# A change to a kernel

A Trainium2 kernel in raw Bass. Each change is traced through the code before it is run; then its result is given, and at the end why.

## The inputs

From the reference program:

~~~python
kernel_name = 'mk_xattn_seq_d2_seqx_r4_2b42ea'
~~~

The reference program's inputs, by name, type and shape:

~~~text
x: float32 [16, 256, 512]
ctx_2048: float32 [16, 256, 512]
mask_BxS2_bf1: bool [16, 256]
L0_xattn_ln1_w: float32 [512]
L0_xattn_ln1_b: float32 [512]
L0_xattn_ln2_w: float32 [512]
L0_xattn_ln2_b: float32 [512]
L0_xattn_maa_x: float32 [512]
L0_xattn_maa_w1: float32 [512, 160]
L0_xattn_maa_w2: float32 [5, 32, 512]
L0_xattn_maa_stack: float32 [5, 512]
L0_xattn_time_decay: float32 [512]
L0_xattn_decay_w1: float32 [512, 64]
L0_xattn_decay_w2: float32 [64, 512]
L0_xattn_faaaa: float32 [32, 16]
L0_xattn_Wr: float32 [512, 512]
L0_xattn_Wk: float32 [512, 512]
L0_xattn_Wv: float32 [512, 512]
L0_xattn_Wg: float32 [512, 512]
L0_xattn_Wo: float32 [512, 512]
L0_xattn_gn_w: float32 [512]
L0_xattn_gn_b: float32 [512]
L0_xattn_ffn_maa_k: float32 [512]
L0_xattn_ffn_maa_r: float32 [512]
L0_xattn_ffn_Wk: float32 [512, 512]
L0_xattn_ffn_Wr: float32 [512, 512]
L0_xattn_ffn_Wv: float32 [512, 512]
L1_xattn_ln1_w: float32 [512]
L1_xattn_ln1_b: float32 [512]
L1_xattn_q_w: float32 [512, 512]
L1_xattn_q_b: float32 [512]
L1_xattn_k_w: float32 [512, 512]
L1_xattn_k_b: float32 [512]
L1_xattn_v_w: float32 [512, 512]
L1_xattn_v_b: float32 [512]
L1_xattn_cproj_w: float32 [512, 512]
L1_xattn_cproj_b: float32 [512]
L1_xattn_ln2_w: float32 [512]
L1_xattn_ln2_b: float32 [512]
L1_xattn_fc_w: float32 [512, 2048]
L1_xattn_fc_b: float32 [2048]
L1_xattn_proj_w: float32 [2048, 512]
L1_xattn_proj_b: float32 [512]
~~~

## The kernel

This version passes the check below. Parts that the changes do not touch are left out, as marked.

~~~python
from contextlib import ExitStack
import concourse.bass as bass
from concourse import mybir
F32 = mybir.dt.float32
F32R = mybir.dt.float32r
U8 = mybir.dt.uint8
ALU = mybir.AluOpType
ACT = mybir.ActivationFunctionType
B, T, E = 16, 256, 512
EC = E // 128
TJ = T // 128
S = 16
MAA, NG, DEC = 32, 5, 64
# ... lines 14 to 22 left out
VB = ["ln1_w", "ln1_b", "q_b", "k_b"]
# ... lines 24 to 29 left out
        self.sem, self.names, self.per = sem, names, len(names)
    def count(self, b, name):
        return b * self.per + self.names.index(name) + 1
def later(b):
    return not isinstance(b, int) or b > 0
def build(nc, x, prev1, prev2, s0, ctxt, mask, vec_a, w_a, maa1, maa2, maa2b, dec1, dec2,
          vec_b, vec_m, w_b, fc_b, rows_b, ident, blocks, sel_in, sel_out, scratch, scratch2, out):
    ctx = ExitStack()
    with ctx:
        def sem(name):
            return ctx.enter_context(nc.semaphore(name))
# ... lines 41 to 45 left out
        idn = sb(ctx, "idn", [128, 128])
        vb = sb(ctx, "vb", [128, len(VB), EC])
        small = sb(ctx, "small", [128, 24])
        banks = [ctx.enter_context(nc.psum_tensor(f"bank{i}", [128, 512], F32)) for i in range(8)]
# ... lines 50 to 118 left out
        halves = ["a", "b"]
        cs = range(EC)
        X_PE = steps("X_PE", ["turn_a", "turn_b", "hid"] + [f"mix{g}{h}" for g in range(NG) for h in halves])
        X_ACT = steps("X_ACT", [f"xn{c}" for c in cs] + ["h1", "h2"])
        X_DVE = steps("X_DVE", ["stat", "mean", "norm", "prev", "shift"] + [f"xx{c}" for c in cs]
                      + [f"mix{g}{c}" for g in range(NG) for c in cs])
        X_POOL = steps("X_POOL", ["eps", "rstd"] + [f"x5{g}{h}" for g in range(NG) for h in halves])
        P_PE = steps("P_PE", ["dh"] + [f"{n}{c}" for c in cs for n in ("zk", "vr")])
        P_ACT = steps("P_ACT", ["dh"] + [f"{n}{c}" for c in cs for n in ("ez", "w", "k", "v", "vhi", "r")])
        P_DVE = steps("P_DVE", [f"vlo{c}" for c in cs])
# ... lines 129 to 134 left out
        elements = [(c, e) for c in cs for e in range(NE)]
# ... lines 136 to 142 left out
        S_POOL = steps("S_POOL", [n for c in cs for q in qs for n in (f"s0{c}{q}", f"rs{c}{q}")])
        S_ACT = steps("S_ACT", [n for c in cs for n in (f"att{c}", f"sq{c}")])
        N_PE = steps("N_PE", [f"var{h}" for h in halves])
        N_ACT = steps("N_ACT", [f"sd{h}" for h in halves])
        N_DVE = steps("N_DVE", [f"{n}{c}" for c in cs for n in ("rstd", "norm", "affine", "gate")])
        K_PE = steps("K_PE", ["wo0", "wo1", "turn_a", "turn_b"] + [f"fk{h}" for h in halves]
                     + ["fr0", "fr1", "fv0", "fv1"])
        K_ACT = steps("K_ACT", [f"xn{c}" for c in cs] + [f"{n}{h}" for h in halves for n in ("relu", "kk")]
                      + ["th0", "th1"])
        K_DVE = steps("K_DVE", ["x10", "x11", "stat", "mean", "norm", "prev", "shift", "xk", "xr"]
# ... lines 153 to 176 left out
        def x_pe1(pe, b):
            pe.wait_ge(X_DVE.sem, X_DVE.count(b, "norm"))
            for h in range(2):
# ... lines 180 to 185 left out
                for c in (2 * h, 2 * h + 1):
                    for j in range(TJ):
                        o = (c % 2) * T + j * 128
                        last = pe.transpose(XB[h][:, o:o + 128], x_t[:, j, c * 128:(c + 1) * 128], idn[:, :])
                last.then_inc(X_PE.sem, 1)
        def x_pe_hid(pe, b):
            pe.wait_ge(X_DVE.sem, X_DVE.count(b, "xx3"))
            pe.wait_ge(X_ACT.sem, X_ACT.count(b, "xn1"))
            for m, (o, n) in enumerate(((0, 128), (T, MAA))):
                for c in cs:
# ... lines 196 to 198 left out
        def x_pe2(pe, b, g):
            if g == 0:
                pe.wait_ge(X_ACT.sem, X_ACT.count(b, "h2"))
            for h in range(2):
                if g:
                    pe.wait_ge(X_DVE.sem, X_DVE.count(b, f"mix{g - 1}{2 * h + 1}"))
                for c in (2 * h, 2 * h + 1):
                    wt = m2[MAA * g:MAA * (g + 1), c * 128:(c + 1) * 128] if g < 4 else m2b[:, c * 128:(c + 1) * 128]
                    hid = h1[MAA * g:MAA * (g + 1), :] if g < 4 else h2[:, :]
                    last = pe.matmul(XB[h][:, (c % 2) * T:(c % 2 + 1) * T], wt, hid, start=True, stop=True)
                last.then_inc(X_PE.sem, 1)
        def x_act1(act, b):
# ... lines 211 to 214 left out
            for c in cs:
# ... lines 216 to 218 left out
        def x_act_hid(act, b):
            if later(b):
                act.wait_ge(X_PE.sem, X_PE.count(b - 1, f"mix{NG - 1}b"))
            act.wait_ge(X_PE.sem, X_PE.count(b, "hid"))
# ... lines 223 to 252 left out
        def x_dve_xx(dve, b):
# ... lines 254 to 256 left out
            for c in cs:
                dve.scalar_tensor_tensor(xx[:, c, :], sx[:, c, :], vcol("maa_x", c), xn[:, c, 1:T + 1],
                                         ALU.mult, ALU.add).then_inc(X_DVE.sem, 1)
        def x_dve2(dve, b, g):
# ... lines 261 to 266 left out
            for c in cs:
                if c % 2 == 0:
                    dve.wait_ge(X_PE.sem, X_PE.count(b, f"mix{g}{halves[c // 2]}"))
# ... lines 270 to 272 left out
        def x_pool1(pool, b):
            if later(b):
                pool.wait_ge(X_DVE.sem, X_DVE.count(b - 1, "norm"))
# ... lines 276 to 287 left out
        def project(pe, bank, half, wt, g, c):
            for i in cs:
# ... lines 290 to 292 left out
        def p_pe(pe, b, c):
            if c == 0:
# ... lines 295 to 297 left out
                for i in cs:
# ... lines 299 to 367 left out
        def g_act(act, b, h, u):
# ... lines 369 to 375 left out
            act.wait_ge(G_PE.sem, G_PE.count(b, f"g{halves[h]}"))
            act.activation(th[:, :, :], PB[h][:, :].rearrange("p (c t) -> p c t", c=2), ACT.Tanh, scale=0.5)\
               .then_inc(G_ACT.sem, 1)
        def g_dve(dve, b, h):
            if later(b):
                dve.wait_ge(N_DVE.sem, N_DVE.count(b - 1, f"gate{2 * h + 1}"))
            dve.wait_ge(G_ACT.sem, G_ACT.count(b, f"th{halves[h]}"))
# ... lines 383 to 495 left out
        def s_act(act, b, c, e):
            if e < BONUS:
                return
            if c == 0:
                if later(b):
                    act.wait_ge(K_PE.sem, K_PE.count(b - 1, "wo1"))
                if later(b):
                    act.wait_ge(N_DVE.sem, N_DVE.count(b - 1, f"norm{EC - 1}"))
# ... lines 504 to 520 left out
        def n_act(act, b, h):
            act.wait_ge(N_PE.sem, N_PE.count(b, f"var{halves[h]}"))
            act.activation(sq[:, 2 * h:2 * h + 2, :], KB[:, :].rearrange("p (c t) -> p c t", c=2), ACT.Sqrt,
                           bias=small[:, 0:1]).then_inc(N_ACT.sem, 1)
        def n_dve(dve, b, c):
            dve.wait_ge(N_ACT.sem, N_ACT.count(b, f"sd{halves[c // 2]}"))
# ... lines 527 to 529 left out
            dve.wait_ge(N_DVE.sem, N_DVE.count(b, f"norm{c}"))
# ... lines 531 to 547 left out
        def k_pe2(pe, b, h):
            if h:
                pe.wait_ge(K_ACT.sem, K_ACT.count(b, "xn1"))
            else:
                pe.wait_ge(K_DVE.sem, K_DVE.count(b, "norm"))
            for c in (2 * h, 2 * h + 1):
                for j in range(TJ):
                    o = (c % 2) * T + j * 128
                    last = pe.transpose(KB[:, o:o + 128], xl[:, j, c * 128:(c + 1) * 128], idn[:, :])
            last.then_inc(K_PE.sem, 1)
        def k_pe_fk(pe, b, h, u):
# ... lines 559 to 565 left out
            for i in cs:
# ... lines 567 to 593 left out
        def k_act1(act, b, h):
# ... lines 595 to 597 left out
            act.wait_ge(K_PE.sem, K_PE.count(b, f"turn_{halves[h]}"))
# ... lines 599 to 601 left out
        def k_act_fk(act, b, h, u):
# ... lines 603 to 608 left out
            act.wait_ge(K_PE.sem, K_PE.count(b, f"fk{halves[h]}"))
            act.activation(kh, KB[:, :].rearrange("p (c t) -> p c t", c=2), ACT.Relu).then_inc(K_ACT.sem, 1)
            act.wait_ge(K_ACT.sem, K_ACT.count(b, f"relu{halves[h]}"))
# ... lines 612 to 646 left out
        def k_dve_xk(dve, b):
# ... lines 648 to 650 left out
            for c in cs:
# ... lines 652 to 654 left out
        def k_dve_xr(dve, b):
# ... lines 656 to 658 left out
            for c in cs:
# ... lines 660 to 672 left out
        def k_pool(pool, b):
            if later(b):
                pool.wait_ge(K_DVE.sem, K_DVE.count(b - 1, "norm"))
# ... lines 676 to 698 left out
        def round_a(eng, p, i, lag):
            def do(name, ahead, *more):
                b = i + ahead
                if name in p and (not isinstance(b, int) or 0 <= b < B):
                    p[name](eng, b, *more)
# ... lines 704 to 706 left out
            for slot in range(-1, len(elements) + lag):
                if 0 <= slot < len(elements):
                    do("S", 0, *elements[slot])
                for name, ahead, *more in SLOTS.get(slot - lag, ()):
                    do(name, ahead, *more)
            for name, ahead, *more in TAIL:
                do(name, ahead, *more)
        def phase_a(eng, p, lag=0):
            def do(name, b, *more):
                if name in p:
                    p[name](eng, b, *more)
            for b in range(2):
# ... lines 719 to 722 left out
                if b:
                    do("proj_in", 0)
                    for c in cs:
# ... lines 726 to 746 left out
            for name, *more in (("wo", 0), ("wo", 1), ("k_stat",), ("k_norm",), ("k_turn", 0), ("k_turn", 1), ("k_shift",), ("k_xk",), ("k_xr",),
                                ("fk", 0), ("fk", 1), ("fr", 0), ("fr", 1), ("fv", 0), ("fv", 1), ("save",)):
                if name in ("wo", "fk", "fr", "fv"):
                    do(name, B - 1, *more, 0)
                    do(name, B - 1, *more, 1)
                    continue
                do(name, B - 1, *more)
        a_done = [X_PE, X_ACT, X_DVE, X_POOL, P_PE, P_ACT, P_DVE, G_PE, G_ACT, G_DVE, S_PE, S_DVE, S_POOL,
                  S_ACT, N_PE, N_ACT, N_DVE, K_PE, K_ACT, K_DVE, K_POOL]
        def end_a(eng):
            for s in a_done:
                eng.wait_ge(s.sem, B * s.per)
            eng.wait_ge(saved, 16 * B)
        ca.close()
        cb = ctx.enter_context(ExitStack())
        WQH = sb(cb, "WQH", [128, 4, EC, E], F32R)
        WQL = sb(cb, "WQL", [128, 4, EC, E], F32R)
        rows = sb(cb, "rows", [128, 2, E])
        mhalf_b = sb(cb, "mhalf_b", [128, TJ])
        h_in = sb(cb, "h_in", [128, TJ, E])
        cx = sb(cb, "cx", [128, EC, T])
        cxh = sb(cb, "cxh", [128, EC, T], F32R)
        cxl = sb(cb, "cxl", [128, EC, T], F32R)
        mk8 = sb(cb, "mk8", [128, T], U8)
        mneg = sb(cb, "mneg", [128, T])
        bstat = sb(cb, "bstat", [128, TJ, 6])
        bmv = sb(cb, "bmv", [128, TJ, 2])
        bve = sb(cb, "bve", [128, TJ])
        brstd = sb(cb, "brstd", [128, TJ])
        hn = sb(cb, "hn", [128, EC, T])
        hnl = sb(cb, "hnl", [128, EC, T], F32R)
        hnh = sb(cb, "hnh", [128, EC, T], F32R)
        qt = sb(cb, "qt", [128, EC, T])
        kt = sb(cb, "kt", [128, EC, T])
        vt = sb(cb, "vt", [128, TJ, E])
        NSC = 4
        sc = sb(cb, "sc", [128, NSC, TJ, T])
        pt = sb(cb, "pt", [128, 2, 2, T])
        mx = sb(cb, "mx", [128, 2, TJ])
        nmx = sb(cb, "nmx", [128, 2, TJ])
        den = sb(cb, "den", [128, 2, TJ])
        rden = sb(cb, "rden", [128, 2, TJ])
        aot = sb(cb, "aot", [128, EC, T])
        aol = sb(cb, "aol", [128, EC, T], F32R)
        aoh = sb(cb, "aoh", [128, EC, T], F32R)
        hb = sb(cb, "hb", [128, TJ, E])
        b_in1 = sem("b_in1")
        m_in = sem("m_in")
        q_in = sem("q_in")
        hc_in = sem("hc_in")
        hb_in = sem("hb_in")
        hid_out = sem("hid_out")
        b_const = sem("b_const")
        split_hi = sem("split_hi")
        split_lo = sem("split_lo")
        hs = range(AH)
        L_PE = steps("L_PE", ["turn_a", "turn_b", "k_a", "q_a", "k_b", "q_b"])
        L_ACT = steps("L_ACT", ["cxh"] + [f"{n}{c}" for c in cs for n in ("hn", "hnh")]
                      + ["k0", "k1", "q0", "q1", "k2", "k3", "q2", "q3"])
        L_DVE = steps("L_DVE", ["stat", "mean", "norm", "cxl", "hnl", "mask"])
        V_PE = steps("V_PE", ["v1", "v0"])
        V_DVE = steps("V_DVE", ["v1", "v0"])
        L_POOL = steps("L_POOL", ["eps", "rstd"])
        TURN, OUT = 3, 4
        A_SLOTS = range(AH + OUT)
        A_PE = steps("A_PE", [n for h in A_SLOTS for n in ([f"s{h}"] if h < AH else [])
                              + ([f"t{h - TURN}"] if 0 <= h - TURN < AH else []) + ([f"o{h - OUT}"] if h >= OUT else [])])
        A_ACT = steps("A_ACT", [n for h in A_SLOTS for n in ([f"p{h - TURN}"] if 0 <= h - TURN < AH else [])
                                + ([f"e{h}"] if h < AH else [])])
        A_DVE = steps("A_DVE", [n for h in A_SLOTS for n in ([f"m{h}", f"n{h}"] if h < AH else [])
                                + ([f"r{h - 1}", f"w{h - 1}"] if 1 <= h <= AH else [])])
        C_PE = steps("C_PE", ["c0", "c1"])
        C_DVE = steps("C_DVE", ["aol_a", "aol_b", "hid0", "hid1"])
        C_ACT = steps("C_ACT", [f"{n}_{h}" for h in halves for n in ("aot", "aoh")])
        C_POOL = steps("C_POOL", ["hb"])
        LB, SB, TBK, OB, CB = banks[0:2], banks[2:4], banks[4], banks[5:7], banks[7]
        def bcol(name, c):
            return vb[:, VB.index(name), c:c + 1]
        def thirds(pe, dst, high, low, moving_high, moving_low, start, stop):
            pe.matmul(dst, high, moving_high, start=start, stop=False)
            pe.matmul(dst, high, moving_low, start=False, stop=False)
            return pe.matmul(dst, low, moving_high, start=False, stop=stop)
        def sp_hc(sp, b):
            if later(b):
                sp.wait_ge(L_DVE.sem, L_DVE.count(b - 1, "mask"))
# ... lines 832 to 847 stand in the diff
                pe.wait_ge(L_DVE.sem, L_DVE.count(b, ("hnl", "cxl")[slot]))
            elif c == 2:
                pe.wait_ge(L_ACT.sem, L_ACT.count(b, f"{'qk'[slot]}1"))
            for i in cs:
                wc = slice(c * 128, (c + 1) * 128)
                last = thirds(pe, LB[slot][:, (c % 2) * T:(c % 2 + 1) * T], WQH[:, slot, i, wc], WQL[:, slot, i, wc],
                              (hnh, cxh)[slot][:, i, :], (hnl, cxl)[slot][:, i, :], i == 0, i == EC - 1)
            if c % 2:
                last.then_inc(L_PE.sem, 1)
        def l_pe_v(pe, b, j, half):
            if half == 0:
                pe.wait_ge(L_ACT.sem, L_ACT.count(b, f"{'qk'[j]}3"))
            for c in (2 * half, 2 * half + 1):
                tok = slice(j * 128, (j + 1) * 128)
                last = thirds(pe, LB[j][:, :], cxh[:, c, tok], cxl[:, c, tok], WQH[:, 2, c, :], WQL[:, 2, c, :],
                              c == 0, c == EC - 1)
            if half:
                last.then_inc(V_PE.sem, 1)
        def l_act(act, b):
            act.wait_ge(hc_in, 48 * b + 48)
# ... lines 868 to 880 stand in the diff
        def l_act_qk(act, b, slot, h):
            if later(b):
                act.wait_ge(A_PE.sem, A_PE.count(b - 1, f"s{8 * h + 7}"))
            act.wait_ge(L_PE.sem, L_PE.count(b, f"{'qk'[slot]}_{halves[h]}"))
            for n in (2 * h, 2 * h + 1):
                act.activation((qt, kt)[slot][:, n, :], LB[slot][:, (n % 2) * T:(n % 2 + 1) * T], ACT.Identity,
                               bias=bcol(("q_b", "k_b")[slot], n)).then_inc(L_ACT.sem, 1)
        def l_dve(dve, b):
            dve.wait_ge(hc_in, 48 * b + 48)
            if later(b):
                dve.wait_ge(L_DVE.sem, L_DVE.count(b - 1, "mean"))
            for j in range(TJ):
                last = dve.bn_stats(bstat[:, j, :], h_in[:, j, :])
            last.then_inc(L_DVE.sem, 1)
            dve.wait_ge(L_DVE.sem, L_DVE.count(b, "stat"))
            if later(b):
                dve.wait_ge(L_POOL.sem, L_POOL.count(b - 1, "eps"))
            alone(dve, passed)
            for j in range(TJ):
                last = dve.bn_aggr(bmv[:, j, :], bstat[:, j, :])
            last.then_inc(L_DVE.sem, 1)
        def l_dve_norm(dve, b):
            dve.wait_ge(L_DVE.sem, L_DVE.count(b, "mean"))
            dve.wait_ge(L_POOL.sem, L_POOL.count(b, "rstd"))
            for j in range(TJ):
                last = dve.tensor_scalar(h_in[:, j, :], h_in[:, j, :], bmv[:, j, 0:1], brstd[:, j:j + 1],
                                         ALU.subtract, ALU.mult)
            last.then_inc(L_DVE.sem, 1)
        def l_dve_low_cx(dve, b):
            if later(b):
                dve.wait_ge(V_PE.sem, V_PE.count(b - 1, "v0"))
            dve.wait_ge(L_ACT.sem, L_ACT.count(b, "cxh"))
            dve.tensor_tensor(cxl[:, :, :], cx[:, :, :], cxh[:, :, :].bitcast(F32), ALU.subtract)\
               .then_inc(L_DVE.sem, 1)
        def l_dve_low(dve, b):
            if later(b):
                dve.wait_ge(L_PE.sem, L_PE.count(b - 1, "q_b"))
            dve.wait_ge(L_ACT.sem, L_ACT.count(b, "hnh3"))
            dve.tensor_tensor(hnl[:, :, :], hn[:, :, :], hnh[:, :, :].bitcast(F32), ALU.subtract)\
               .then_inc(L_DVE.sem, 1)
        def l_dve_mask(dve, b):
            if later(b):
                dve.wait_ge(A_DVE.sem, A_DVE.count(b - 1, f"m{AH - 1}"))
            dve.tensor_scalar(mneg[:, :], mk8[:, :], 0.0, MASKED, ALU.is_equal, ALU.mult).then_inc(L_DVE.sem, 1)
        def l_dve_v(dve, b, j, half):
            if half == 0:
                return
            if j == 1:
                if later(b):
                    dve.wait_ge(A_PE.sem, A_PE.count(b - 1, f"o{AH - 1}"))
            dve.wait_ge(V_PE.sem, V_PE.count(b, f"v{j}"))
            dve.tensor_tensor(vt[:, j, :], LB[j][:, :], rows[:, 0, :], ALU.add).then_inc(V_DVE.sem, 1)
        def l_pool(pool, b):
            if later(b):
                pool.wait_ge(L_DVE.sem, L_DVE.count(b - 1, "norm"))
            pool.wait_ge(L_DVE.sem, L_DVE.count(b, "mean"))
            alone(pool, passed)
            pool.tensor_scalar(bve[:, :], bmv[:, :, 1], 1.0, EPS, ALU.mult, ALU.add).then_inc(L_POOL.sem, 1)
            pool.wait_ge(L_POOL.sem, L_POOL.count(b, "eps"))
            pool.tensor_tensor(brstd[:, :], bve[:, :], mhalf_b[:, :], ALU.pow).then_inc(L_POOL.sem, 1)
        def head(h):
            return h // 4, 32 * (h % 4)
        def a_pe(pe, b, h):
            if h == 0:
                pe.wait_ge(L_ACT.sem, L_ACT.count(b, "q1"))
            if h == AH // 2:
                pe.wait_ge(L_ACT.sem, L_ACT.count(b, "q1"))
            if h == AH // 2:
                pe.wait_ge(L_ACT.sem, L_ACT.count(b, f"q{EC - 1}"))
            if h < AH:
                c, p = head(h)
                if h >= 2:
                    pe.wait_ge(A_DVE.sem, A_DVE.count(b, f"m{h - 2}"))
                else:
                    if later(b):
                        pe.wait_ge(A_DVE.sem, A_DVE.count(b - 1, f"m{AH - 2 + h}"))
                for j in range(TJ):
                    last = pe.matmul(SB[h % 2][:, j * T:(j + 1) * T], qt[p:p + HD, c, j * 128:(j + 1) * 128],
                                     kt[p:p + HD, c, :], start=True, stop=True)
                last.then_inc(A_PE.sem, 1)
            if 0 <= h - TURN < AH:
# ... lines 962 to 968 left out
                for i in range(2):
                    for j in range(TJ):
                        o = i * T + j * 128
                        last = pe.transpose(TBK[:, o:o + 128], sc[:, n % NSC, j, i * 128:(i + 1) * 128], idn[:, :])
                last.then_inc(A_PE.sem, 1)
            if h >= OUT:
# ... lines 975 to 977 left out
                if n == 0:
                    pe.wait_ge(V_DVE.sem, V_DVE.count(b, "v0"))
                if n % (AH // 2) == 0:
                    if later(b):
                        pe.wait_ge(C_ACT.sem, C_ACT.count(b - 1, f"aoh_{halves[c // 2]}"))
# ... lines 983 to 986 left out
        def a_dve(dve, b, h):
            if h < AH:
                dve.wait_ge(A_PE.sem, A_PE.count(b, f"s{h}"))
                if h >= NSC:
                    dve.wait_ge(A_ACT.sem, A_ACT.count(b, f"e{h - NSC}"))
                else:
                    if later(b):
                        dve.wait_ge(A_ACT.sem, A_ACT.count(b - 1, f"e{AH - 1}"))
                if h == 0:
                    dve.wait_ge(L_DVE.sem, L_DVE.count(b, "mask"))
                alone(dve, passed)
                for j in range(TJ):
                    last = dve.tensor_tensor_reduce(out=sc[:, h % NSC, j, :], in0=SB[h % 2][:, j * T:(j + 1) * T],
                                                    in1=mneg[:, :], scale=1.0, scalar=MASKED, op0=ALU.add, op1=ALU.max,
                                                    accum_out=mx[:, h % 2, j:j + 1])
                last.then_inc(A_DVE.sem, 1)
                dve.wait_ge(A_DVE.sem, A_DVE.count(b, f"m{h}"))
                if h >= 2:
                    dve.wait_ge(A_ACT.sem, A_ACT.count(b, f"e{h - 2}"))
                dve.tensor_scalar(nmx[:, h % 2, :], mx[:, h % 2, :], -SCALE, None, ALU.mult).then_inc(A_DVE.sem, 1)
            if 1 <= h <= AH:
                n = h - 1
                dve.wait_ge(A_ACT.sem, A_ACT.count(b, f"e{n}"))
                dve.reciprocal(rden[:, n % 2, :], den[:, n % 2, :]).then_inc(A_DVE.sem, 1)
                dve.wait_ge(A_DVE.sem, A_DVE.count(b, f"r{n}"))
                for j in range(TJ):
                    last = dve.tensor_scalar(sc[:, n % NSC, j, :], sc[:, n % NSC, j, :], rden[:, n % 2, j:j + 1], None,
                                             ALU.mult)
                last.then_inc(A_DVE.sem, 1)
        def a_act(act, b, h):
            if 0 <= h - TURN < AH:
                n = h - TURN
                act.wait_ge(A_PE.sem, A_PE.count(b, f"t{n}"))
                act.activation(pt[:, n % 2], TBK[:, :].rearrange("p (i t) -> p i t", i=2), ACT.Copy).then_inc(A_ACT.sem, 1)
            if h < AH:
                act.wait_ge(A_DVE.sem, A_DVE.count(b, f"n{h}"))
                for j in range(TJ):
                    last = act.activation(sc[:, h % NSC, j, :], sc[:, h % NSC, j, :], ACT.Exp, bias=nmx[:, h % 2, j:j + 1],
                                          scale=SCALE, accum_out=den[:, h % 2, j:j + 1])
                last.then_inc(A_ACT.sem, 1)
        def sp_hb(sp, b):
            if later(b):
                sp.wait_ge(hid_out, 16 * b)
            sp.dma_start(hb[:, :, :], scratch[b].rearrange("(j p) e -> p j e", p=128)).then_inc(hb_in, 16)
        def sp_hid(sp, b):
            sp.wait_ge(C_DVE.sem, C_DVE.count(b, "hid1"))
            sp.dma_start(scratch2[b].rearrange("(j p) e -> p j e", p=128), hb[:, :, :]).then_inc(hid_out, 16)
        def c_pe_out(pe, b, j, half):
            if half == 0:
                if j:
                    pe.wait_ge(C_DVE.sem, C_DVE.count(b, "hid0"))
                else:
                    pe.wait_ge(C_DVE.sem, C_DVE.count(b, "aol_b"))
            for c in (2 * half, 2 * half + 1):
                tok = slice(j * 128, (j + 1) * 128)
                last = thirds(pe, CB[:, :], aoh[:, c, tok], aol[:, c, tok], WQH[:, 3, c, :], WQL[:, 3, c, :],
                              c == 0, c == EC - 1)
            if half:
                last.then_inc(C_PE.sem, 1)
        def c_dve_low(dve, b, h):
            if later(b):
                dve.wait_ge(C_PE.sem, C_PE.count(b - 1, "c1"))
            dve.wait_ge(C_ACT.sem, C_ACT.count(b, f"aoh_{halves[h]}"))
            half = slice(2 * h, 2 * h + 2)
            dve.tensor_tensor(aol[:, half, :], aot[:, half, :], aoh[:, half, :].bitcast(F32), ALU.subtract)\
               .then_inc(C_DVE.sem, 1)
        def c_dve_hid(dve, b, j, half):
            if half == 0:
                return
            if j == 0:
                dve.wait_ge(C_POOL.sem, C_POOL.count(b, "hb"))
            dve.wait_ge(C_PE.sem, C_PE.count(b, f"c{j}"))
            dve.tensor_tensor(hb[:, j, :], CB[:, :], hb[:, j, :], ALU.add).then_inc(C_DVE.sem, 1)
        def c_act(act, b, h):
            if later(b):
                act.wait_ge(C_DVE.sem, C_DVE.count(b - 1, "aol_b"))
            if later(b):
                act.wait_ge(C_PE.sem, C_PE.count(b - 1, "c1"))
            act.wait_ge(A_PE.sem, A_PE.count(b, f"o{AH // 2 * (h + 1) - 1}"))
            for dst in (aot[:, 2 * h:2 * h + 2, :], aoh[:, 2 * h:2 * h + 2, :]):
                act.activation(dst, OB[h][:, :].rearrange("p (c t) -> p c t", c=2), ACT.Copy).then_inc(C_ACT.sem, 1)
        def c_pool(pool, b):
            pool.wait_ge(hb_in, 16 * b + 16)
# ... lines 1070 to 1082 stand in the diff
                b = i + ahead
                if name in p and (not isinstance(b, int) or 0 <= b < B):
                    p[name](eng, b, *more)
            do("hc", 1)
            do("hb", -1)
            for slot in range(AH + OUT + lag):
                if slot < AH + OUT:
                    do("A", 0, slot)
                for name, ahead, *more in B_SLOTS.get(slot - lag, ()):
                    do(name, ahead, *more)
        def phase_b(eng, p, lag=0):
            def do(name, b, *more):
                if name in p:
# ... lines 1096 to 1102 stand in the diff
            for name in ("split", "need"):
                do(name, 1)
            round_b(eng, p, 0, lag)
            round_b(eng, p, 1, lag)
            with eng.Fori(2, B - 1) as i:
                round_b(eng, p, i, lag)
            round_b(eng, p, B - 1, lag)
            for name, *more in (("hb",), ("C_low", 1), ("C_hb",), ("C_out", 0, 0), ("C_out", 0, 1),
                                ("C_out", 1, 0), ("C_out", 1, 1), ("hid",)):
                do(name, B - 1, *more)
        b_done = [V_PE, V_DVE, L_PE, L_ACT, L_DVE, L_POOL, A_PE, A_ACT, A_DVE, C_PE, C_DVE, C_ACT, C_POOL]
        def end_b(eng):
            for s in b_done:
                eng.wait_ge(s.sem, B * s.per)
            eng.wait_ge(hid_out, 16 * B)
        cb.close()
        cc = ctx.enter_context(ExitStack())
        WMH = sb(cc, "WMH", [128, 8, EC, E], F32R)
        WML = sb(cc, "WML", [128, 8, EC, E], F32R)
        vm = sb(cc, "vm", [128, len(VM), EC])
        fcb = sb(cc, "fcb", [128, FC])
        pbias = sb(cc, "pbias", [128, E])
        mhalf_m = sb(cc, "mhalf_m", [128, TJ])
        hm = sb(cc, "hm", [128, TJ, E])
        mstat = sb(cc, "mstat", [128, TJ, 6])
        mmv = sb(cc, "mmv", [128, TJ, 2])
        mve = sb(cc, "mve", [128, TJ])
        mrstd = sb(cc, "mrstd", [128, TJ])
        y = sb(cc, "y", [128, EC, T])
        yh = sb(cc, "yh", [128, EC, T], F32R)
        yl = sb(cc, "yl", [128, EC, T], F32R)
        RING = 3
        gl = sb(cc, "gl", [128, 2, T])
        glh = sb(cc, "glh", [128, RING, T], F32R)
        gll = sb(cc, "gll", [128, RING, T], F32R)
        hp = sb(cc, "hp", [128, TJ, E])
        RAW_AT = (4, 5, 0, 1, 2, 3, 4, 5)
        c_in = sem("c_in")
        quarter6_in = sem("quarter6_in")
        quarter7_in = sem("quarter7_in")
        m_const = sem("m_const")
        hm_in = sem("hm_in")
        hp_in = sem("hp_in")
        stored = sem("stored")
        msplit_hi = sem("msplit_hi")
        msplit_lo = sem("msplit_lo")
        fs = range(FC)
        M_PE = steps("M_PE", ["turn_a", "turn_b"])
        M_ACT = steps("M_ACT", [f"y{c}" for c in cs])
        M_DVE = steps("M_DVE", ["stat", "mean", "norm"])
        M_POOL = steps("M_POOL", ["eps", "rstd"])
        Y_ACT = steps("Y_ACT", ["high"])
        Y_DVE = steps("Y_DVE", ["low"])
        F_PE = steps("F_PE", [f"f{c}" for c in fs])
        F_ACT = steps("F_ACT", [f"g{c}" for c in fs])
        F_DVE = steps("F_DVE", [f"{n}{c}" for c in fs for n in ("high", "low")])
        O_PE = steps("O_PE", [f"o{c}" for c in fs])
        O_DVE = steps("O_DVE", ["out0", "out1"])
        O_POOL = steps("O_POOL", ["hp"])
        MB, FB, PRB = banks[0:2], banks[2:5], banks[5:7]
        OLAG = 2
        NB = len(FB)
        def sp_hm(sp, b):
            if later(b):
                sp.wait_ge(M_PE.sem, M_PE.count(b - 1, "turn_b"))
            sp.dma_start(hm[:, :, :], scratch2[b].rearrange("(j p) e -> p j e", p=128)).then_inc(hm_in, 16)
        def m_dve_stat(dve, b):
            dve.wait_ge(hm_in, 16 * b + 16)
            if later(b):
                dve.wait_ge(M_DVE.sem, M_DVE.count(b - 1, "mean"))
            for j in range(TJ):
                last = dve.bn_stats(mstat[:, j, :], hm[:, j, :])
            last.then_inc(M_DVE.sem, 1)
            dve.wait_ge(M_DVE.sem, M_DVE.count(b, "stat"))
            if later(b):
                dve.wait_ge(M_POOL.sem, M_POOL.count(b - 1, "eps"))
            alone(dve, passed)
            for j in range(TJ):
                last = dve.bn_aggr(mmv[:, j, :], mstat[:, j, :])
            last.then_inc(M_DVE.sem, 1)
        def m_pool(pool, b):
            if later(b):
                pool.wait_ge(M_DVE.sem, M_DVE.count(b - 1, "norm"))
# ... lines 1186 to 1197 left out
        def m_pe(pe, b):
            pe.wait_ge(M_DVE.sem, M_DVE.count(b, "norm"))
            if later(b):
                pe.wait_ge(M_ACT.sem, M_ACT.count(b - 1, "y3"))
            for h in range(2):
                for c in (2 * h, 2 * h + 1):
                    for j in range(TJ):
                        o = (c % 2) * T + j * 128
                        last = pe.transpose(MB[h][:, o:o + 128], hm[:, j, c * 128:(c + 1) * 128], idn[:, :])
                last.then_inc(M_PE.sem, 1)
        def m_act(act, b):
            if later(b):
                act.wait_ge(Y_DVE.sem, Y_DVE.count(b - 1, "low"))
            for c in cs:
                act.wait_ge(M_PE.sem, M_PE.count(b, f"turn_{halves[c // 2]}"))
# ... lines 1213 to 1222 left out
        def f_pe(pe, b, c):
# ... lines 1224 to 1231 left out
            for i in cs:
# ... lines 1233 to 1302 left out
        def round_c(eng, p, i):
            def do(name, ahead, *more):
                b = i + ahead
                if name in p and (not isinstance(b, int) or 0 <= b < B):
                    p[name](eng, b, *more)
            for c in fs:
                if isinstance(i, int) and i == 0:
                    if c % 2 and c < 12 and "part" in p:
                        p["part"](eng, (c + 3) // 2)
                    if c % 2 == 0 and c >= 4 and "need" in p:
                        p["need"](eng, c // 2)
# ... lines 1314 to 1322 left out
        def phase_c(eng, p):
            for name, n in (("hm", 0), ("part", 0), ("M_stat", 0), ("M_norm", 0), ("part", 1), ("M_turn", 0), ("Y", 0),
                            ("need", 1)):
# ... lines 1326 to 1332 left out
        loads_mix = [(seli32, sel_in), (va[:, :, :], vec_a), (idn[:, :], ident),
# ... lines 1334 to 1370 left out
        def _(sp):
# ... lines 1372 to 1382 left out
            phase_b(sp, {"hc": sp_hc, "hb": sp_hb, "hid": sp_hid})
# ... lines 1384 to 1389 left out
        def _(act):
# ... lines 1391 to 1396 left out
            phase_b(act, {"split": act_split, "L_cx": l_act, "L_turn": l_act_turn, "E_qk": l_act_qk, "A": a_act, "C_ao": c_act})
# ... lines 1398 to 1402 left out
        def _(dve):
# ... lines 1404 to 1416 left out
            phase_b(dve, {"split": dve_split, "L_stat": l_dve, "L_norm": l_dve_norm, "L_cx": l_dve_low_cx, "L_low": l_dve_low, "L_mask": l_dve_mask, "L_v": l_dve_v,
                          "A": a_dve, "C_low": c_dve_low, "C_out": c_dve_hid}, 1)
# ... lines 1419 to 1421 left out
        def _(pool):
# ... lines 1423 to 1429 left out
            phase_b(pool, {"L_stat": l_pool, "C_hb": c_pool})
# ... lines 1431 to 1436 left out
        def _(pe):
# ... lines 1438 to 1443 left out
            phase_b(pe, {"need": pe_split, "L_turn": l_pe, "L_qk": l_pe_qk, "L_v": l_pe_v, "A": a_pe,
                         "C_out": c_pe_out})
            end_b(pe)
            phase_c(pe, {"need": pe_need, "M_turn": m_pe, "F": f_pe, "O": o_pe})
def kernel(**inputs):
# ... lines 1449 to 1464 left out
    arrays = {
# ... lines 1466 to 1480 left out
        "vec_b": cols([l1("ln1_w"), l1("ln1_b"), l1("q_b"), l1("k_b")]),
# ... lines 1482 to 1502 left out
~~~

## The check

Each version is built for the chip and then run in the instruction-level simulator with its race detector on. The run must end, and the outputs must be finite and agree with the reference within bounds. A version can fail by a data race, a semaphore race, a deadlock, NaN or inf, wrong values, a read of memory that it has not written, or a refusal by the build. The simulator fills memory that was never written with NaN and refuses most reads of bytes that still belong to an earlier tile.

## Change 1, to the kernel above

~~~diff
--- before.py
+++ after.py
@@ -832,16 +832,16 @@
             sp.dma_start(h_in[:, :, :], scratch[b].rearrange("(j p) e -> p j e", p=128)).then_inc(hc_in, 16)
             sp.dma_start(cx[:, :, :], ctxt[b].rearrange("(c p) t -> p c t", p=128)).then_inc(hc_in, 16)
             sp.dma_start(mk8[:, :], mask[b].partition_broadcast(128)).then_inc(hc_in, 16)
-        def l_pe(pe, b):
-            pe.wait_ge(L_DVE.sem, L_DVE.count(b, "norm"))
-            if later(b):
-                pe.wait_ge(V_DVE.sem, V_DVE.count(b - 1, "v0"))
-            for h in range(2):
-                for c in (2 * h, 2 * h + 1):
-                    for j in range(TJ):
-                        o = (c % 2) * T + j * 128
-                        last = pe.transpose(LB[h][:, o:o + 128], h_in[:, j, c * 128:(c + 1) * 128], idn[:, :])
-                last.then_inc(L_PE.sem, 1)
+        def l_pe(pe, b, h):
+            if h == 0:
+                pe.wait_ge(L_DVE.sem, L_DVE.count(b, "norm"))
+                if later(b):
+                    pe.wait_ge(V_DVE.sem, V_DVE.count(b - 1, "v0"))
+            for c in (2 * h, 2 * h + 1):
+                for j in range(TJ):
+                    o = (c % 2) * T + j * 128
+                    last = pe.transpose(LB[h][:, o:o + 128], h_in[:, j, c * 128:(c + 1) * 128], idn[:, :])
+            last.then_inc(L_PE.sem, 1)
         def l_pe_qk(pe, b, slot, c):
             if c == 0:
                 pe.wait_ge(L_ACT.sem, L_ACT.count(b, "hnh3"))
@@ -868,13 +868,14 @@
             if later(b):
                 act.wait_ge(V_PE.sem, V_PE.count(b - 1, "v0"))
             act.activation(cxh[:, :, :], cx[:, :, :], ACT.Copy).then_inc(L_ACT.sem, 1)
-        def l_act_turn(act, b):
-            if later(b):
-                act.wait_ge(L_DVE.sem, L_DVE.count(b - 1, "hnl"))
-            if later(b):
-                act.wait_ge(L_PE.sem, L_PE.count(b - 1, "q_b"))
-            for c in cs:
-                act.wait_ge(L_PE.sem, L_PE.count(b, f"turn_{halves[c // 2]}"))
+        def l_act_turn(act, b, h):
+            if h == 0:
+                if later(b):
+                    act.wait_ge(L_DVE.sem, L_DVE.count(b - 1, "hnl"))
+                if later(b):
+                    act.wait_ge(L_PE.sem, L_PE.count(b - 1, "q_b"))
+            act.wait_ge(L_PE.sem, L_PE.count(b, f"turn_{halves[h]}"))
+            for c in (2 * h, 2 * h + 1):
                 for dst in (hn[:, c, :], hnh[:, c, :]):
                     act.activation(dst, LB[c // 2][:, (c % 2) * T:(c % 2 + 1) * T], ACT.Identity,
                                    bias=bcol("ln1_b", c), scale=bcol("ln1_w", c)).then_inc(L_ACT.sem, 1)
@@ -1070,13 +1071,14 @@
             pool.tensor_tensor(hb[:, :, :], hb[:, :, :], rows[:, 1, :].unsqueeze(1).broadcast_to([128, TJ, E]), ALU.add)\
                 .then_inc(C_POOL.sem, 1)
         B_SLOTS = {
-            0: [("L_v", 0, 1, 0), ("L_v", 0, 1, 1), ("C_low", -1, 1), ("C_hb", -1), ("L_stat", 1)], 1: [("L_v", 0, 0, 0)],
-            2: [("L_v", 0, 0, 1)], 3: [("L_norm", 1)], 4: [("C_out", -1, 0, 0), ("L_cx", 1)], 5: [("L_turn", 1)],
-            6: [("C_out", -1, 0, 1), ("L_low", 1)], 8: [("L_qk", 1, 1, 0)], 9: [("L_qk", 1, 1, 1), ("E_qk", 1, 1, 0)],
-            10: [("C_out", -1, 1, 0)], 11: [("C_out", -1, 1, 1), ("hid", -1)],
-            12: [("L_qk", 1, 0, 0)], 13: [("L_qk", 1, 0, 1), ("E_qk", 1, 0, 0)], 14: [("C_ao", 0, 0)], 15: [("C_low", 0, 0)],
-            16: [("L_qk", 1, 1, 2)], 17: [("L_qk", 1, 1, 3), ("E_qk", 1, 1, 1), ("L_mask", 1)],
-            18: [("L_qk", 1, 0, 2)], 19: [("L_qk", 1, 0, 3), ("C_ao", 0, 1), ("E_qk", 1, 0, 1)],
+            0: [("L_v", 0, 1, 0), ("L_v", 0, 1, 1), ("C_low", -1, 1), ("C_hb", -1)], 1: [("L_v", 0, 0, 0)],
+            2: [("L_v", 0, 0, 1)], 3: [("L_stat", 1)], 4: [("C_out", -1, 0, 0), ("L_cx", 1)],
+            5: [("C_out", -1, 0, 1), ("L_norm", 1)], 6: [("C_out", -1, 1, 0)], 7: [("L_turn", 1, 0), ("C_out", -1, 1, 1)],
+            8: [("L_turn", 1, 1), ("hid", -1)], 9: [("L_qk", 1, 1, 0), ("L_low", 1)],
+            10: [("L_qk", 1, 1, 1), ("E_qk", 1, 1, 0)], 11: [("L_qk", 1, 0, 0)], 12: [("L_qk", 1, 0, 1), ("E_qk", 1, 0, 0)],
+            13: [("L_qk", 1, 1, 2), ("C_ao", 0, 0)], 14: [("L_qk", 1, 1, 3), ("C_low", 0, 0)], 15: [("L_qk", 1, 0, 2)],
+            16: [("E_qk", 1, 1, 1), ("L_mask", 1)], 17: [("L_qk", 1, 0, 3)], 18: [("E_qk", 1, 0, 1)],
+            19: [("C_ao", 0, 1)],
         }
         def round_b(eng, p, i, lag):
             def do(name, ahead, *more):
@@ -1096,7 +1098,7 @@
                     p[name](eng, b, *more)
             if "split" in p:
                 p["split"](eng, 0)
-            for name, *more in (("L_stat",), ("L_norm",), ("L_cx",), ("L_turn",), ("L_low",), ("need",), ("L_qk", 1, 0), ("L_qk", 1, 1),
+            for name, *more in (("L_stat",), ("L_norm",), ("L_cx",), ("L_turn", 0), ("L_turn", 1), ("L_low",), ("need",), ("L_qk", 1, 0), ("L_qk", 1, 1),
                                 ("E_qk", 1, 0), ("L_qk", 0, 0), ("L_qk", 0, 1), ("E_qk", 0, 0), ("L_qk", 1, 2),
                                 ("L_qk", 1, 3), ("E_qk", 1, 1), ("L_qk", 0, 2), ("L_qk", 0, 3), ("E_qk", 0, 1), ("L_mask",)):
                 do(name, 0, *more)
~~~

### Trace

1. The diff, in order.
 - `l_pe` takes `h`; its two waits sit under `if h == 0`. Touches LB[0], LB[1] (banks 0 and 1), `h_in`, `L_PE`.
 - `l_act_turn` takes `h`; the WAR waits sit under `h == 0` and the turn wait is hoisted out of the `c` loop. Touches `hn`, `hnh`, `L_ACT`.
 - `B_SLOTS` is rewritten: the `L_stat`, `L_norm`, `L_turn`, `L_qk`, `E_qk`, `L_low`, `L_mask`, `C_out`, `hid`, `C_ao` and `C_low` entries move.
 - The prologue calls `("L_turn", 0), ("L_turn", 1)`.

2. `l_pe`. With h=0, c runs 0,1 and j 0,1, four transposes into LB[0], then one increment (turn_a). With h=1 the same goes into LB[1] (turn_b). Does the h=1 half lose a wait? PE runs h=0 first on the same queue, and its waits precede both. The operands are the old ones. This closes, provided that the "norm" count means what its name says; that depends on step 5.

3. `l_act_turn`. h=0 waits turn_a and issues hn0, hnh0, hn1, hnh1; h=1 waits turn_b and issues hn2 to hnh3. The `L_ACT` list is cxh, hn0, hnh0 ... hnh3, k0, k1, q0, q1, k2, k3, q2, q3, so the increments keep their order. Hoisting the wait drops only a repeat of it.

4. Counted semaphores must be raised in list order on each engine, so each engine's order in a round is compared with its list.
 - PE, `L_PE` = turn_a, turn_b, k_a, q_a, k_b, q_b: slots 7, 8, then k at 9 and 10, q at 11 and 12, k at 13 and 14, q at 15 and 17. It matches.
 - ACT, `L_ACT`: cxh at 4, turns at 7 and 8, `E_qk` k at 10, q at 12, k at 16, q at 18. It matches.
 - DVE, `C_DVE` = aol_a, aol_b, hid0, hid1: for one b, `C_low` 0 at slot 14, `C_low` 1 at next round's slot 0, hid0 at 5, hid1 at 7. It matches.
 - ACT, `C_ACT`: `C_ao` at 13 and 19. It matches.
 - Pool: "L_stat" raises eps and rstd, "C_hb" raises hb. It matches.

5. DVE, `L_DVE = steps("L_DVE", ["stat", "mean", "norm", "cxl", "hnl", "mask"])`. The DVE map sends "L_stat" to `l_dve`, "L_norm" to `l_dve_norm`, "L_cx" to `l_dve_low_cx`. New slots: `L_stat` at 3 (two increments), `L_cx` at 4, `L_norm` at 5, `L_low` at 9, `L_mask` at 16. The real order is stat, mean, cxl, norm, hnl, mask. Before the change it was `L_norm` 3, `L_cx` 4. So norm and cxl are now raised in swapped order within a round.
 Numbers for b=1 in round 0 (per = 6): base 6; stat makes 7, mean 8, cxl 9, norm 10. `count(1, "norm")` is 1*6+2+1 = 9, which the cxl increment supplies. `count(1, "cxl")` is 10, supplied by norm. The prologue for b=0 lists `L_norm` before `L_cx`, so b=0 is still right.

6. Who waits for "norm"? PE: `pe.wait_ge(L_DVE.sem, L_DVE.count(b, "norm"))`, then transposes of `h_in[:, j, ...]`. At 9 the cxl subtraction has completed, but `l_dve_norm`, which writes `h_in` in place by `dve.tensor_scalar(h_in[:, j, :], h_in[:, j, :], ...)`, comes later on DVE. The wait no longer covers that write.

7. Does any other PE wait cover it? DVE runs with lag 1, so the slot-5 list is issued after `a_dve` at h=6, in the order `C_out` (hid0), then `L_norm`. PE at slot 7 issues `a_pe` h=7 and then `L_turn`.
 - For s7, PE waits on m5, issued in DVE's h=5.
 - The t4 and o3 waits have lines left out (962-968, 975-977); the data they consume, w4 and p3, needs DVE only up to h=5 (w4 is `w{h - 1}` at h=5). What else those lines may wait on is not printed.
 - PE's `C_out` 1,0 at slot 6 waits `C_DVE` "hid0" of b-1; in round 0 b-1 is absent, and in later rounds hid0 is issued just before norm, not after it.
 - `V_DVE` "v0" of b-1 is raised far earlier.
 No printed line orders norm's write of `h_in` before PE's read.

8. Could norm still be finished by queue order? PE and DVE are independent queues; the Trainium skill says engines synchronise only through semaphores. Norm itself waits on `L_POOL` rstd, while PE's transposes need only count 9. The read and the write of `h_in` are unordered on any timing: both orders are possible, and a detector sees the conflict in either.

9. The other reader of a swapped count: `l_pe_qk` for slot 1 waits "cxl" (10), now raised by norm after cxl, so cxl is in place. `l_pool` waits for the "norm" count of b-1, but also for "mean" of b, issued later on DVE than all of b-1, so `bmv` and `brstd` stay covered. `sp_hc` waits "mask" = 6, after everything in that batch. These close.

10. Does a hang come earlier? In round 0, DVE's `L_cx` waits for cxh (ACT slot 4) and V_PE v0 (PE slot 2), both reached. `L_norm` waits rstd: Pool needs only mean. hid0 needs c0, finished by PE at slot 5; PE's slot-6 wait for hid0 needs DVE through h=6, which needs s6, issued by PE before that wait. `E_qk` at slot 16 waits s15, issued at PE slot 15; k c=2 waits k1 from ACT slot 10, q c=2 waits q1 from slot 12. `C_ao` 0 at 13 waits o7, issued at h=11. No cycle appears among the printed lines.

11. Bank use: turns reach LB after V_DVE v0, q and k matmuls after hnh3, and their second halves after the readers' counts. No new bank conflict appears.

12. Weighing: the swapped norm/cxl order is met at batch 1 in the first round and recurs for each later one. All `L_DVE` increments come from DVE in queue order, so that semaphore has no competing increments; the fault is the unordered `h_in` access between DVE's normalisation and PE's transposes. Untimely reads could also give wrong values, but the detector should report the conflict first. The forecast is a data race.

Verdict before the run: it fails with a data race (chance of passing: 3 in 100).

### Result

The version failed with a data race.

~~~text
RaceCondition: Single-core race (core 0)
WRITE(h_in) without proper synchronization with prior op READ(h_in) which is PE instruction #5933, but this WRITE is only synchronized with PE instructions through #5918.
Prior Instruction I-10676 :  PE Matmult wait:S[V_DVE]>=2 out=[dt.float32@bank0_set:[[512, 128], [1, 128]]] in=[dt.float32@idn_set:[[128, 128], [1, 128]], dt.float32@h_in_set:[[1024, 128], [1, 128]]] start_tensor_calc=True stop_tensor_calc=True is_transpose=True tile_size=(128, 128) tile_position=(0, 0) 
Current Instruction I-4506 : DVE TensorScalarPtr wait:S[L_POOL]>=4 out=[dt.float32@h_in_set:[[1024, 128], [1, 512]]] in=[dt.float32@h_in_set:[[1024, 128], [1, 512]], dt.float32@bmv_set:[[4, 128], [1, 1]], dt.float32@brstd_set:[[2, 128], [1, 1]]] op0=AluOpType.subtract reverse0=False op1=AluOpType.mult reverse1=False apply_transpose=False is_tensor_scalar_addr=False is_scalar_tensor_tensor=False is_tensor_tensor_scan=False negate_second_output=False 
~~~

## Trying a fix

Steps 5 to 7 found this. The message shows it at batch 1: `L_POOL` >= 4 is its rstd, `V_DVE` >= 2 batch 0's v0. Norm must raise its count before cxl; moving `L_cx` behind `L_norm` does so, leaving list and prologue alone. No other printed list is out of order.

~~~diff
--- before.py
+++ after.py
@@ -1073,6 +1073,6 @@
         B_SLOTS = {
             0: [("L_v", 0, 1, 0), ("L_v", 0, 1, 1), ("C_low", -1, 1), ("C_hb", -1)], 1: [("L_v", 0, 0, 0)],
-            2: [("L_v", 0, 0, 1)], 3: [("L_stat", 1)], 4: [("C_out", -1, 0, 0), ("L_cx", 1)],
-            5: [("C_out", -1, 0, 1), ("L_norm", 1)], 6: [("C_out", -1, 1, 0)], 7: [("L_turn", 1, 0), ("C_out", -1, 1, 1)],
+            2: [("L_v", 0, 0, 1)], 3: [("L_stat", 1)], 4: [("C_out", -1, 0, 0)],
+            5: [("C_out", -1, 0, 1), ("L_norm", 1), ("L_cx", 1)], 6: [("C_out", -1, 1, 0)], 7: [("L_turn", 1, 0), ("C_out", -1, 1, 1)],
             8: [("L_turn", 1, 1), ("hid", -1)], 9: [("L_qk", 1, 1, 0), ("L_low", 1)],
             10: [("L_qk", 1, 1, 1), ("E_qk", 1, 1, 0)], 11: [("L_qk", 1, 0, 0)], 12: [("L_qk", 1, 0, 1), ("E_qk", 1, 0, 0)],
~~~

For batch 1 norm now raises `L_DVE` to 9 and cxl to 10, so PE's transposes wait for the write of `h_in`. ACT's cxh moves to slot 5, still ahead of the turns at 7; DVE meets cxl after h=6, and PE needs it at slot 9. The waits among printed lines form no cycle, and no count or space grows. A second fault hidden by this one remains possible, but the other counts and bank hand-overs hold. Chance of passing: 90 in 100.

The patched version passed the check.

The run confirms that the swapped pair was the fault and that the order norm, cxl passes; the patched version was not run on a chip. The patch cures the fault and keeps the rest of the change. It moves `L_cx` from slot 4, where it also stood before the change, to slot 5, on ACT as well as DVE. "Norm must raise its count before cxl" is too strong: swapping both names in the `L_DVE` list and both entries in the prologue would also agree by the code.

## Why change 1 failed

`count` turns a name into its position in the list, so an engine has to raise a semaphore in list order for a wait on a name to mean that step; this rule comes from the code. Before the change `L_norm` in slot 3 stood ahead of `L_cx` in slot 4, which protected the same PE wait.

A chip could be harmed too (not run): the Trainium skill's architecture page says engines synchronise only through semaphores, so PE could transpose rows not yet normalised.

The trace in hindsight. Step 5 decided the case by comparing DVE's issue order with the `L_DVE` list, and steps 6 to 8 followed it to `h_in`; these hold. Step 7 left open whether the unprinted lines of `a_pe` hold another covering wait. The message settles that none does, since it gives the read as the prior operation and the write as not ordered after it. The patched version shows that the halved turns and the other slot moves pass this check once norm comes before cxl. What step 9 says of the failing version, that the "cxl" wait and the Pool stay covered, was not tested by the run.

To carry over. When a schedule table is rearranged and semaphore counts are computed from a list of names, compare each engine's new issue order with the list of every semaphore it raises, in the steady rounds as well as the prologue.
